# A change to a kernel

A Trainium2 kernel in Tile for eight cores. Each change is traced through the code before it is run; then its result is given, and at the end why.

## The inputs

From the reference program:

~~~python
kernel_name = 'mk_seq_postln_d1_jaxref_r4_9938ad'
~~~

The reference program's inputs, by name, type and shape, before any split over the cores:

~~~text
L0_attn_x: bfloat16 [8, 1024, 256]
L0_attn_w_qkv: bfloat16 [256, 768]
L0_attn_w_out: bfloat16 [256, 256]
L0_ffn_fc1_A: bfloat16 [64, 256, 64]
L0_ffn_fc1_B: bfloat16 [64, 64, 1024]
L0_ffn_fc2_A: bfloat16 [64, 1024, 64]
L0_ffn_fc2_B: bfloat16 [64, 64, 256]
L0_ffn_fc1_logits: bfloat16 [64]
L0_ffn_fc2_logits: bfloat16 [64]
~~~

## The kernel

This version passes the check below.

~~~python
import contextlib
import numpy as np
import ml_dtypes
import concourse.bass as bass
from concourse import mybir
from concourse.libnrt import PhysicalAddress, get_dma_mask_from_physical, logical_to_physical_core_id
F32 = mybir.dt.float32
BF = mybir.dt.bfloat16
U32 = mybir.dt.uint32
ALU = mybir.AluOpType
ACTF = mybir.ActivationFunctionType
AX = mybir.AxisListType
P = 128
NT = 8
D = 256
H = 16
HD = 16
FF = 1024
NR = 8
ALL = ("core_a", "core_b", "hbm")
def input_shard_spec():
    return {
        "L0_attn_x": (ALL, None, None),
        "L0_ffn_fc1_A": (None, "core_a", None),
        "L0_ffn_fc1_B": (None, None, ("core_b", "hbm")),
        "L0_ffn_fc2_A": (None, ALL, None),
    }
C_ID, C_COS, C_SIN, C_IOTA, C_LT, C_RQ, C_I = 0, 128, 256, 384, 512, 576, 577
C_SPLIT = 578
C_CAUSAL, C_BLK = 578, 706
C_END = 842
def _tables():
    scale = float(HD ** (-0.25))
    half = HD // 2
    inv = (1.0 / np.float32(10000.0) ** (np.arange(half, dtype=np.float32) / np.float32(half))).astype(np.float32)
    fr = np.arange(NT * P, dtype=np.float32)[:, None] * inv[None, :]
    cos = np.cos(fr).astype(np.float32) * scale
    sin = np.sin(fr).astype(np.float32) * scale
    bt = np.zeros((P, C_END), np.float32)
    for t in range(NT):
        c, s = cos[t * P:(t + 1) * P], sin[t * P:(t + 1) * P]
        bt[:, C_COS + t * 16:C_COS + t * 16 + 16] = np.concatenate([c, c], 1)
        bt[:, C_SIN + t * 16:C_SIN + t * 16 + 16] = np.concatenate([-s, s], 1)
    bt[:, C_ID:C_ID + P] = np.eye(P)
    j, i = np.meshgrid(np.arange(P), np.arange(P), indexing="ij")
    bt[:, C_CAUSAL:C_CAUSAL + P] = (i >= j)
    for h in range(8):
        bt[h * 16:(h + 1) * 16, C_BLK + h * 17:C_BLK + (h + 1) * 17] = 1.0
    ii = np.arange(P)
    bt[:, C_IOTA:C_IOTA + P] = (ii % 32)[None, :]
    bt[:, C_LT:C_LT + 64] = (np.arange(64)[None, :] < ii[:, None])
    bt[:, C_RQ] = ii // 32
    bt[:, C_I] = ii
    return bt.astype(ml_dtypes.bfloat16)
def send(nc, cc, arm, sem, every, mine, out, t0, n):
    lg = arm.logical
    r = lg % NR
    phys = [logical_to_physical_core_id(lg - r + k, arm.node_id_4, trn_type="TRN2") for k in range(NR)]
    masks = [get_dma_mask_from_physical(p, phys[0]) for p in phys]
    dst = PhysicalAddress.from_phys(phys[0])
    cols = slice(t0 * D, (t0 + n) * D)
    if r:
        cc.remote_dma(every[:, r - 1, cols], mine[:, t0:t0 + n, :].rearrange("p t d -> p (t d)"), remote_sem=sem,
                      pid=dst.pnc, routing_id=dst.rid, dma_engine_mask=masks[r])
    else:
        cc.wait_entry_barrier(synchronizes=[])
        cc.wait_inc(sem, sum(m.bit_count() for m in masks[1:]), acquire=[every[:, :, cols]])
        for t in range(t0, t0 + n):
            nc.sync.dma_start(out=out[1:NR, t * P:(t + 1) * P, :].rearrange("r p d -> p r d"),
                              in_=every[:, :, t * D:(t + 1) * D])
def kernel(tc, ins, outs):
    nc = tc.nc
    x_d, wqkv_d, wout_d = ins["L0_attn_x"], ins["L0_attn_w_qkv"], ins["L0_attn_w_out"]
    a1_d, b1_d = ins["L0_ffn_fc1_A"], ins["L0_ffn_fc1_B"]
    a2_d, b2_d = ins["L0_ffn_fc2_A"], ins["L0_ffn_fc2_B"]
    lg = [ins["L0_ffn_fc1_logits"], ins["L0_ffn_fc2_logits"]]
    out = outs[0]
    bt_d = nc.inline_tensor(_tables(), name="ktab_bf")
    ENG = mybir.EngineType
    CH = [list(range(NR))]
    with (
        tc.sbuf_pool(name="pers", bufs=1) as pp,
        tc.sbuf_pool(name="work", bufs=3) as wp,
        tc.psum_pool(name="ps", bufs=1) as ps,
        contextlib.ExitStack() as es,
    ):
        es.enter_context(tc.manual_schedule(engines={ENG.PE, ENG.Activation, ENG.DVE, ENG.Pool}))
        def S(shape, dt=F32, name="s_ps"):
            return ps.tile(shape, dt, name=name, tag="S", bufs=4)
        def O(shape, dt=F32, name="o_ps"):
            return ps.tile(shape, dt, name=name, tag="O", bufs=3)
        tmp = {}
        lrow = pp.tile([64, 2, 64], BF, name="lrow")
        cst = pp.tile([P, 3], F32, name="cst")
        ones = pp.tile([64, P], F32, name="ones")
        bt = pp.tile([P, C_END], BF, name="bt")
        x_sb = pp.tile([P, NT, D], BF, name="x_sb")
        wqkv = pp.tile([P, 2, 768], BF, name="wqkv")
        wout = pp.tile([P, 2, D], BF, name="wout")
        xv = x_d[0].rearrange("(t p) d -> p t d", p=P)
        nc.sync.dma_start(out=x_sb[:, 0:2], in_=xv[:, 0:2])
        nc.scalar.dma_start(out=bt[:, 0:C_SPLIT], in_=bt_d[:, 0:C_SPLIT])
        nc.sync.dma_start(out=wqkv[:], in_=wqkv_d.rearrange("(a p) n -> p a n", p=P))
        for s in range(2):
            nc.gpsimd.dma_start(out=lrow[:, s, :], in_=lg[s].rearrange("(o k) -> o k", o=1).to_broadcast([64, 64]))
        nc.sync.dma_start(out=x_sb[:, 2:4], in_=xv[:, 2:4])
        nc.scalar.dma_start(out=bt[:, C_SPLIT:C_END], in_=bt_d[:, C_SPLIT:C_END])
        nc.sync.dma_start(out=x_sb[:, 4:8], in_=xv[:, 4:8])
        nc.sync.dma_start(out=wout[:], in_=wout_d.rearrange("(a p) n -> p a n", p=P))
        ident = bt[:, C_ID:C_ID + P]
        causal = bt[:, C_CAUSAL:C_CAUSAL + P]
        every = pp.tile([P, NR - 1, NT * D], BF, name="every")
        vaug = pp.tile([P, NT, H, 17], BF, name="vaug")
        qx = [pp.tile([P, 2, D], BF, name=f"qx{i}") for i in range(3)]
        nc.gpsimd.memset(cst[:, 2:3], -0.5)
        nc.gpsimd.memset(ones[:], 1.0)
        nc.gpsimd.memset(vaug[:, :, :, 16:17], 1.0)
        for q in qx:
            nc.gpsimd.memset(q[:], 0.0)
        xT = pp.tile([P, 2, NT, P], BF, name="xT")
        qT = pp.tile([P, 2, 2, NT, P], BF, name="qT")
        kT = pp.tile([P, 2, NT, P], BF, name="kT")
        ktok = pp.tile([P, NT, D], BF, name="ktok")
        def xtr(t, tag, eng):
            xt_ps = tag([P, 2, P], BF, name="xt_ps")
            for a in range(2):
                nc.tensor.transpose(xt_ps[:, a, :], x_sb[:, t, a * P:(a + 1) * P], ident)
            eng(out=xT[:, :, t, :], in_=xt_ps[:])
        lcol = pp.tile([64, 2], F32, name="lcol")
        nmax = pp.tile([64, 2], F32, name="nmax")
        gt = pp.tile([64, 2], F32, name="gt")
        eq = pp.tile([64, 2], F32, name="eq")
        rank = pp.tile([64, 2], F32, name="rank")
        ee = pp.tile([64, 2, 2], F32, name="ee")
        esel = pp.tile([64, 2], F32, name="esel")
        junk = pp.tile([64, 6, 64], F32, name="junk")
        perm = pp.tile([64, 2, P], F32, name="perm")
        permb = pp.tile([64, 2, P], BF, name="permb")
        idx = [(pp.tile([32, 1], U32, name=f"idxa{s}"), pp.tile([P, 1], U32, name=f"idxb{s}")) for s in range(2)]
        wsel = [pp.tile([P, 1], F32, name=f"w{s}") for s in range(2)]
        def topk_a():
            nc.vector.tensor_copy(out=cst[:, 0:2], in_=bt[:, C_RQ:C_RQ + 2])
            for s in range(2):
                nc.vector.scalar_tensor_tensor(out=junk[:, s], in0=lrow[:, s, :], scalar=1.0, in1=ident[0:64, 0:64],
                                               op0=ALU.mult, op1=ALU.mult, accum_out=lcol[:, s:s + 1])
            nc.vector.tensor_reduce(out=nmax[:], in_=lrow[:], axis=AX.X, op=ALU.max, negate=True)
            for s in range(2):
                nc.vector.tensor_scalar(out=junk[:, 4 + s], in0=lrow[:, s, :], scalar1=lcol[:, s:s + 1], scalar2=None,
                                        op0=ALU.is_gt, op1=ALU.add, accum_out=gt[:, s:s + 1])
                nc.vector.scalar_tensor_tensor(out=junk[:, 2 + s], in0=lrow[:, s, :], scalar=lcol[:, s:s + 1],
                                               in1=bt[0:64, C_LT:C_LT + 64], op0=ALU.is_equal, op1=ALU.mult,
                                               accum_out=eq[:, s:s + 1])
            nc.vector.tensor_tensor(out=rank[:], in0=gt[:], in1=eq[:], op=ALU.add)
            for s in range(2):
                nc.vector.tensor_scalar(out=permb[:, s, :], in0=bt[0:64, C_IOTA:C_IOTA + P], scalar1=rank[:, s:s + 1],
                                        scalar2=None, op0=ALU.is_equal)
                nc.scalar.activation(out=ee[:, s, 1:2], in_=lcol[:, s:s + 1], func=ACTF.Exp, bias=nmax[:, s:s + 1])
        def topk_b():
            pi = O([P, 2], name="pi")
            for s in range(2):
                nc.tensor.matmul(pi[:, s:s + 1], lhsT=permb[:, s, :], rhs=bt[0:64, C_I:C_I + 1], start=True, stop=True)
            for s in range(2):
                nc.vector.tensor_copy(out=idx[s][0][:], in_=pi[0:32, s:s + 1])
                nc.vector.tensor_scalar(out=idx[s][1][:], in0=pi[:, s:s + 1], scalar1=4.0, scalar2=cst[:, 0:1],
                                        op0=ALU.mult, op1=ALU.add)
        def topk_c():
            for s in range(2):
                nc.scalar.copy(out=perm[:, s, :], in_=permb[:, s, :])
                nc.vector.scalar_tensor_tensor(out=esel[:, s:s + 1], in0=rank[:, s:s + 1], scalar=31.5,
                                               in1=ee[:, s, 1:2], op0=ALU.is_lt, op1=ALU.mult)
            pw = O([P, 4], name="pw")
            for s in range(2):
                nc.tensor.matmul(pw[:, 2 * s:2 * s + 1], lhsT=perm[:, s, :], rhs=ee[:, s, 1:2], start=True, stop=True)
                nc.tensor.matmul(pw[:, 2 * s + 1:2 * s + 2], lhsT=ones[:], rhs=esel[:, s:s + 1], start=True, stop=True)
            tmp["pw"] = pw
        def topk_d():
            pw = tmp.pop("pw")
            for s in range(2):
                rs = pp.tile([P, 1], F32, name=f"rs{s}")
                nc.vector.reciprocal(out=rs[:], in_=pw[:, 2 * s + 1:2 * s + 2])
                nc.vector.tensor_tensor(out=wsel[s][:], in0=pw[:, 2 * s:2 * s + 1], in1=rs[:], op=ALU.mult)
        abig, bbig = [], []
        RUN = 8192 - 48
        def gathers():
            for s, (ad, bd) in enumerate(((a1_d, b1_d), (a2_d, b2_d))):
                idxa, idxb = idx[s]
                ab = pp.tile([P, 8192], BF, name=f"ab{s}")
                bb = pp.tile([P, 16, 256], BF, name=f"bb{s}")
                for rq in range(4):
                    nc.gpsimd.indirect_dma_start(
                        out=ab[32 * rq:32 * rq + 32, 0:RUN], out_offset=None,
                        in_=ad.rearrange("k d r -> k (d r)"),
                        in_offset=bass.IndirectOffsetOnAxis(ap=idxa[:, 0:1], axis=0),
                        element_offset=rq * 16)
                nc.gpsimd.indirect_dma_start(
                    out=bb[:].rearrange("p a b -> p (a b)"), out_offset=None,
                    in_=bd.rearrange("k (q r) f -> (k q) (r f)", q=4),
                    in_offset=bass.IndirectOffsetOnAxis(ap=idxb[:, 0:1], axis=0))
                abig.append(ab)
                bbig.append(bb)
        def qkv(t):
            qk_ps = S([P, 512], name="qk_ps")
            v_ps = O([P, 256], name="v_ps")
            for a in range(2):
                nc.tensor.matmul(qk_ps[:], lhsT=xT[:, a, t, :], rhs=wqkv[:, a, 0:512], start=(a == 0), stop=(a == 1))
            for a in range(2):
                nc.tensor.matmul(v_ps[:], lhsT=xT[:, a, t, :], rhs=wqkv[:, a, 512:768], start=(a == 0), stop=(a == 1))
            tmp["qkv", t] = (qk_ps, v_ps)
        def evac(t):
            qk_ps, v_ps = tmp.pop(("qkv", t))
            qk = wp.tile([P, 512], BF, name="qk")
            nc.scalar.copy(out=qk[:], in_=qk_ps[:])
            nc.scalar.copy(out=vaug[:, t, :, 0:16], in_=v_ps[:].rearrange("p (h e) -> p h e", h=H))
            tmp["qk", t] = qk
        def rope(t, pool_add):
            qk = tmp.pop(("qk", t))
            ta = wp.tile([P, 512], BF, name="ta")
            tb = wp.tile([P, 512], BF, name="tb")
            cosv = bt[:, C_COS + t * 16:C_COS + t * 16 + 16].unsqueeze(1).to_broadcast([P, 32, 16])
            nc.vector.tensor_tensor(out=ta[:].rearrange("p (h e) -> p h e", e=16),
                                    in0=qk[:].rearrange("p (h e) -> p h e", e=16), in1=cosv, op=ALU.mult)
            qk4 = qk[:].rearrange("p (h u e) -> p h u e", u=2, e=8)
            tb4 = tb[:].rearrange("p (h u e) -> p h u e", u=2, e=8)
            for u in range(2):
                sv = bt[:, C_SIN + t * 16 + u * 8:C_SIN + t * 16 + u * 8 + 8].unsqueeze(1).to_broadcast([P, 32, 8])
                nc.vector.tensor_tensor(out=tb4[:, :, u, :], in0=qk4[:, :, 1 - u, :], in1=sv, op=ALU.mult)
            tt = wp.tile([P, 512], BF, name="tt")
            (nc.gpsimd if pool_add else nc.vector).tensor_tensor(out=tt[:], in0=ta[:], in1=tb[:], op=ALU.add)
            tmp["tt", t] = tt
        def expo(t):
            tt = tmp["tt", t]
            te = wp.tile([P, 512], BF, name="te")
            nc.scalar.activation(out=te[:], in_=tt[:], func=ACTF.Exp)
            tmp["te", t] = te
        def elu(t):
            tt, te = tmp.pop(("tt", t)), tmp.pop(("te", t))
            t1 = wp.tile([P, 512], BF, name="t1")
            nc.vector.tensor_scalar(out=t1[:], in0=tt[:], scalar1=1.0, scalar2=None, op0=ALU.add)
            tu = wp.tile([P, 512], BF, name="tu")
            nc.vector.tensor_scalar(out=tu[:], in0=te[:], scalar1=1.0, scalar2=None, op0=ALU.min)
            q = qx[t % 3]
            for o in range(2):
                def ev(ap):
                    return ap.rearrange("p (g o e) -> p g o e", o=2, e=16)[:, :, o, :]
                nc.vector.tensor_tensor(out=ev(q[:, o, :]), in0=ev(t1[:, 0:256]), in1=ev(tu[:, 0:256]), op=ALU.max)
            nc.vector.tensor_tensor(out=ktok[:, t, :], in0=t1[:, 256:512], in1=tu[:, 256:512], op=ALU.max)
        def qktr(t):
            q = qx[t % 3]
            tr = S([P, 6, P], BF, name="tr_ps")
            for a in range(2):
                for o in range(2):
                    nc.tensor.transpose(tr[:, a * 2 + o, :], q[:, o, a * P:(a + 1) * P], ident)
                nc.tensor.transpose(tr[:, 4 + a, :], ktok[:, t, a * P:(a + 1) * P], ident)
            tmp["tr", t] = tr
        def trevac(t):
            tr = tmp.pop(("tr", t))
            nc.vector.tensor_copy(out=qT[:, :, :, t, :].rearrange("p a o k -> p (a o) k"), in_=tr[:, 0:4, :])
            nc.scalar.copy(out=kT[:, :, t, :], in_=tr[:, 4:6, :])
        def ok(t):
            return 0 <= t < NT
        def a1_period(t, mid=None):
            if ok(t + 4):
                xtr(t + 4, O, nc.scalar.copy)
            if ok(t + 2):
                qkv(t + 2)
            if ok(t + 1):
                evac(t + 1)
            if ok(t):
                rope(t, t >= 4)
                expo(t)
            if mid:
                mid()
            if ok(t - 1):
                elu(t - 1)
                qktr(t - 1)
            if ok(t - 2):
                trevac(t - 2)
        x1 = pp.tile([P, NT, D], BF, name="x1")
        eps_nh = cst[:, 2:3]
        def ln_stats(key, src_ps):
            st6 = wp.tile([P, 6], F32, name="st6")
            mv = wp.tile([P, 2], F32, name="mv")
            nc.vector.bn_stats(out=st6[:], in_=src_ps)
            nc.vector.bn_aggr(out=mv[:], in_=st6[:])
            tmp[key] = mv
        def ln_rstd(key, neg):
            mv = tmp[key]
            ve = wp.tile([P, 1], F32, name="ve")
            rstd = wp.tile([P, 1], F32, name="rstd")
            nc.gpsimd.tensor_scalar(out=ve[:], in0=mv[:, 1:2], scalar1=1e-5, scalar2=None, op0=ALU.add)
            nc.gpsimd.tensor_tensor(out=rstd[:], in0=ve[:], in1=eps_nh, op=ALU.pow)
            nmr = None
            if neg:
                nmr = wp.tile([P, 1], F32, name="nmr")
                nc.gpsimd.tensor_scalar(out=nmr[:], in0=mv[:, 0:1], scalar1=rstd[:], scalar2=-1.0, op0=ALU.mult,
                                        op1=ALU.mult)
            tmp[key] = (mv, rstd, nmr)
        def scores(t):
            sc = [S([P, 2, 2, P], name="sc") for _ in range(4)]
            for a in range(2):
                for g in range(4):
                    r = slice(32 * g, 32 * g + 32)
                    nc.tensor.matmul(sc[g][:, a, :, :], lhsT=kT[r, a, t, :], rhs=qT[r, a, :, t, :],
                                     start=(a == 0), stop=(a == 1), skip_group_check=True)
            tmp["sc", t] = sc
        def masks_dve(t, g):
            sc, sT = tmp["sc", t], tmp["sT", t]
            nc.vector.tensor_tensor(
                out=sT[:, g].rearrange("p a o k -> p (a o) k"), in0=sc[g][:].rearrange("p a o k -> p (a o) k"),
                in1=causal.unsqueeze(1).to_broadcast([P, 4, P]), op=ALU.mult)
        def masks_pool(t):
            sc = tmp["sc", t]
            sT = wp.tile([P, 4, 2, 2, P], BF, name="sT")
            for g in (2, 3):
                sr = wp.tile([P, 4, P], BF, name="sr")
                nc.scalar.copy(out=sr[:], in_=sc[g][:].rearrange("p a o k -> p (a o) k"))
                nc.gpsimd.affine_select(out=sT[:, g].rearrange("p a o k -> p (a o) k"), in_=sr[:],
                                        pattern=[[0, 4], [1, P]], compare_op=ALU.is_ge, fill=0.0, base=0,
                                        channel_multiplier=-1)
            tmp["sT", t] = sT
        def state(t):
            if t == 0:
                tmp["st_ps"] = ps.tile([P, 2, 136], F32, name="st_ps", tag="ST", bufs=1)
            for a in range(2):
                nc.tensor.matmul(tmp["st_ps"][:, a, :], lhsT=ktok[:, t, a * P:(a + 1) * P],
                                 rhs=vaug[:, t, a * 8:(a + 1) * 8, :],
                                 start=(t == 0 and a == 0), stop=True, skip_group_check=True)
        def stmask(t):
            st = wp.tile([P, 2, 136], BF, name="st")
            nc.vector.tensor_tensor(out=st[:], in0=tmp["st_ps"][:],
                                    in1=bt[:, C_BLK:C_BLK + 136].unsqueeze(1).to_broadcast([P, 2, 136]), op=ALU.mult)
            tmp["st", t] = st
        def inter(t):
            ot = O([P, 512], name="o_ps")
            tmp["ot", t] = ot
            tmp["o", t] = o_ps = ot[:, 0:272].rearrange("p (h e) -> p h e", e=17)
            if t == 0:
                return
            st = tmp.pop(("st", t))
            for a in range(2):
                for o in range(2):
                    nc.tensor.matmul(ot[:, a * 136:(a + 1) * 136], lhsT=qT[:, a, o, t, :], rhs=st[:, a, :],
                                     start=(a == 0 and o == 0), stop=False, skip_group_check=True)
        def pv(t):
            o_ps = tmp["o", t]
            first = t == 0
            sT = tmp.pop(("sT", t))
            for g in (0, 1, 2, 3):
                for a in range(2):
                    for o in range(2):
                        h = a * 8 + 2 * g + o
                        last = (g == 3 and a == 1 and o == 1)
                        nc.tensor.matmul(o_ps[:, h, :], lhsT=sT[:, g, a, o, :], rhs=vaug[:, t, h, :],
                                         start=first, stop=last, skip_group_check=True)
                        first = False
        def den(t):
            dn = wp.tile([P, H], F32, name="dn")
            nc.vector.tensor_scalar(out=dn[:], in0=tmp["o", t][:, :, 16], scalar1=1e-6, scalar2=None, op0=ALU.max)
            tmp["dn", t] = dn
        def rec(t):
            rc = wp.tile([P, H], F32, name="rc")
            nc.vector.reciprocal(out=rc[:], in_=tmp.pop(("dn", t))[:])
            tmp["rc", t] = rc
        def obm(t):
            o_ps = tmp.pop(("o", t))
            ob = wp.tile([P, D], BF, name="ob")
            nc.vector.tensor_tensor(out=ob[:].rearrange("p (h e) -> p h e", e=16), in0=o_ps[:, :, 0:16],
                                    in1=tmp.pop(("rc", t))[:].unsqueeze(2).to_broadcast([P, H, 16]), op=ALU.mult)
            tmp["ob", t] = ob
        def bnst(key, src_ps):
            st6 = wp.tile([P, 6], F32, name="st6")
            nc.vector.bn_stats(out=st6[:], in_=src_ps)
            tmp[key] = st6
        def bnag(key):
            mv = wp.tile([P, 2], F32, name="mv")
            nc.vector.bn_aggr(out=mv[:], in_=tmp[key][:])
            tmp[key] = mv
        def otr(t):
            ob = tmp.pop(("ob", t))
            ot = tmp["ot", t][:, 288:416].bitcast(BF).rearrange("p (a k) -> p a k", a=2)
            for a in range(2):
                nc.tensor.transpose(ot[:, a, :], ob[:, a * P:(a + 1) * P], ident)
            oT = wp.tile([P, 2, P], BF, name="oT")
            nc.scalar.copy(out=oT[:], in_=ot)
            tmp["oT", t] = oT
        def wo(t):
            oT = tmp.pop(("oT", t))
            y = tmp.pop(("ot", t))[:, 0:256]
            for a in range(2):
                nc.tensor.matmul(y, lhsT=oT[:, a, :], rhs=wout[:, a, :], start=(a == 0), stop=False,
                                 skip_group_check=True)
            for a in range(2):
                nc.tensor.matmul(y[:, a * P:(a + 1) * P], lhsT=xT[:, a, t, :], rhs=ident, start=False,
                                 stop=(a == 1), skip_group_check=True)
            tmp["y", t] = y
        def x1norm(t):
            mv, rstd, nmr = tmp.pop(("mva", t))
            y = tmp.pop(("y", t))
            nc.scalar.activation(out=x1[:, t, :], in_=y, func=ACTF.Identity, bias=nmr[:], scale=rstd[:])
        def a2_period(t, mid=None, dve=None, pe=None):
            if ok(t):
                masks_pool(t)
                masks_dve(t, 0)
                masks_dve(t, 1)
            if ok(t - 3):
                x1norm(t - 3)
            if ok(t + 1):
                scores(t + 1)
            if mid:
                mid()
            if ok(t) and t < NT - 1:
                state(t)
            if ok(t - 1):
                den(t - 1)
            if ok(t - 2):
                bnst(("mva", t - 2), tmp["y", t - 2])
            if ok(t - 1):
                rec(t - 1)
            if ok(t - 2):
                bnag(("mva", t - 2))
                ln_rstd(("mva", t - 2), True)
            if ok(t - 1):
                obm(t - 1)
            if ok(t + 1) and t >= 0:
                stmask(t + 1)
            if dve:
                dve()
            if pe:
                pe()
            if ok(t - 1):
                otr(t - 1)
            if ok(t):
                inter(t)
                pv(t)
            if ok(t - 1):
                wo(t - 1)
        wmine = pp.tile([P, 512], BF, name="wmine")
        wall = pp.tile([P, NR, 512], BF, name="wall")
        asc = [pp.tile([P, P, 16], BF, name=f"asc{s}") for s in range(2)]
        def ascale(s):
            nc.vector.tensor_scalar(out=asc[s][:], in0=abig[s][:].rearrange("p (d r) -> p d r", r=64)[:, :, 0:16],
                                    scalar1=wsel[s][:], scalar2=None, op0=ALU.mult)
        def compose(s, r0, r1):
            if r0 == 0:
                tmp["w_ps"] = O([P, 256], name="w_ps")
            w_ps = tmp["w_ps"]
            for r in range(r0, r1):
                nc.tensor.matmul(w_ps[:], lhsT=asc[s][:, :, r], rhs=bbig[s][:, r, :], start=(r == 0), stop=(r == 15))
            if r1 == 16:
                nc.scalar.copy(out=wmine[:, s * 256:(s + 1) * 256], in_=w_ps[:])
        def wgather():
            with tc.collective(replica_groups=CH, shared_outs=[wall[:]], sems=1) as cc:
                (recv,) = cc.sems
                inc = cc.remote_dma_broadcast_einops(wall[:], wmine[:], remote_sem=recv, repeat="R p f -> S p R f")
                cc.wait_inc(recv, inc, acquire=[wall[:]])
        mine = pp.tile([P, NT, D], BF, name="mine")
        def x1tr(t):
            x1t_ps = ps.tile([P, 2, P], BF, name="x1t_ps", tag="ST", bufs=1)
            for a in range(2):
                nc.tensor.transpose(x1t_ps[:, a, :], x1[:, t, a * P:(a + 1) * P], ident)
            x1T = wp.tile([P, 2, P], BF, name="x1T")
            nc.vector.tensor_copy(out=x1T[:], in_=x1t_ps[:])
            tmp["x1T", t] = x1T
        def ffn1(t):
            x1T = tmp["x1T", t]
            hT = wp.tile([P, 8, P], BF, name="hT")
            for hf in range(2):
                h_ps = S([P, 4, P], name="h_ps")
                for j in range(4):
                    ft_i = hf * 4 + j
                    for a in range(2):
                        c0 = (ft_i % 2) * P
                        nc.tensor.matmul(h_ps[:, j, :], lhsT=wall[:, a * 4 + ft_i // 2, c0:c0 + P], rhs=x1T[:, a, :],
                                         start=(j == 0 and a == 0), stop=(a == 1), skip_group_check=True)
                nc.scalar.activation(out=hT[:, hf * 4:(hf + 1) * 4, :], in_=h_ps[:], func=ACTF.Gelu_apprx_tanh)
            tmp["hT", t] = hT
        def ffn2(t):
            x1T, hT = tmp.pop(("x1T", t)), tmp.pop(("hT", t))
            y_ps = O([P, D], name="y2_ps")
            for f in range(8):
                nc.tensor.matmul(y_ps[:], lhsT=hT[:, f, :], rhs=wall[:, f, 256:512], start=(f == 0), stop=(f == 7))
            tmp["y2", t] = y_ps
        def fnorm(t):
            y_ps = tmp.pop(("y2", t))
            yr = wp.tile([P, D], F32, name="yr")
            nc.vector.tensor_tensor(out=yr[:], in0=y_ps[:], in1=x1[:, t, :], op=ALU.add)
            bnst(("mvf", t), yr[:])
            bnag(("mvf", t))
            ln_rstd(("mvf", t), False)
            mv, rstd, _ = tmp.pop(("mvf", t))
            nc.vector.tensor_scalar(out=mine[:, t, :], in0=yr[:], scalar1=mv[:, 0:1], scalar2=rstd[:],
                                    op0=ALU.subtract, op1=ALU.mult)
        PIECES = [(0, 2), (2, 2), (4, 2), (6, 1), (7, 1)]
        def send_piece(cc, i):
            t0, n = PIECES[i]
            nc.sync.dma_start(out=out[0, t0 * P:(t0 + n) * P, :].rearrange("(t p) d -> p t d", p=P),
                              in_=mine[:, t0:t0 + n, :])
            for arm in tc.SwitchCoreId([ENG.Pool, ENG.SP], n=256):
                send(nc, cc, arm, cc.sems[i], every, mine, out, t0, n)
        xtr(0, O, nc.vector.tensor_copy)
        xtr(1, O, nc.scalar.copy)
        topk_a()
        qkv(0)
        topk_b()
        gathers()
        qkv(1)
        evac(0)
        xtr(2, O, nc.scalar.copy)
        xtr(3, O, nc.scalar.copy)
        for t in range(0, NT):
            mid = {1: topk_c, 2: topk_d, 6: lambda: ascale(0)}.get(t)
            a1_period(t, mid)
            if t == 7:
                compose(0, 0, 8)
        a2_period(-1)
        a1_period(NT)
        compose(0, 8, 16)
        a2_period(0, mid=lambda: a1_period(NT + 1), dve=lambda: ascale(1))
        a2_period(1, pe=lambda: compose(1, 0, 8))
        a2_period(2, pe=lambda: compose(1, 8, 16))
        a2_period(3)
        wgather()
        a2_period(4)
        a2_period(5)
        a2_period(6)
        a2_period(7)
        cc2 = es.enter_context(tc.collective(replica_groups=CH, shared_outs=[every[:]], sems=len(PIECES)))
        a2_period(8)
        a2_period(9)
        a2_period(10)
        nxt = 0
        for t in range(-2, NT + 2):
            if ok(t + 2):
                x1tr(t + 2)
            if ok(t + 1):
                ffn1(t + 1)
            if ok(t):
                ffn2(t)
            if ok(t - 1):
                fnorm(t - 1)
            if nxt < len(PIECES) and sum(PIECES[nxt]) <= t:
                send_piece(cc2, nxt)
                nxt += 1
~~~

## The check

Each version is built for the chip and then run in the instruction-level simulator with its race detector on. The run must end, and the outputs must be finite and agree with the reference within bounds. A version can fail by a data race, a semaphore race, a deadlock, NaN or inf, wrong values, a read of memory that it has not written, or a refusal by the build. The simulator fills memory that was never written with NaN and refuses most reads of bytes that still belong to an earlier tile. Tile gives a tile its slot at its first write; tiles of one tag take their slots in the order in which the code first writes them, while other ready work may be reordered; a deadlock over slots is found when the kernel is built. The race detector takes semaphore waits and drains, with what follows from them, as order. Queue order serves between TensorE's matmuls and transposes, except in the row-tile case below; on another engine it does not order a compute instruction's write after an earlier compute instruction's read, whatever the distance. It also counts as data races, when nothing orders them, two engines on one PSUM bank and 32-partition quadrant, reads included; two matmuls from different row tiles of one tiling mode into one bank and quadrant; and two Pool instructions in which different Q7 cores both read or both write the same 16 partitions, the cores being counted from each operand's start partition. A wait on an engine's compute instruction covers its earlier compute instructions. Most reads of SBUF or PSUM bytes last written under another tensor's name are refused, padding included.

## Change 1, to the kernel above

~~~diff
--- before.py
+++ after.py
@@ -206,12 +206,13 @@
             for a in range(2):
                 nc.tensor.matmul(v_ps[:], lhsT=xT[:, a, t, :], rhs=wqkv[:, a, 512:768], start=(a == 0), stop=(a == 1))
             tmp["qkv", t] = (qk_ps, v_ps)
-        def evac(t):
-            qk_ps, v_ps = tmp.pop(("qkv", t))
+        def evac_qk(t):
             qk = wp.tile([P, 512], BF, name="qk")
-            nc.scalar.copy(out=qk[:], in_=qk_ps[:])
+            nc.scalar.copy(out=qk[:], in_=tmp["qkv", t][0][:])
+            tmp["qk", t] = qk
+        def evac_v(t):
+            v_ps = tmp.pop(("qkv", t))[1]
             nc.scalar.copy(out=vaug[:, t, :, 0:16], in_=v_ps[:].rearrange("p (h e) -> p h e", h=H))
-            tmp["qk", t] = qk
         def rope(t, pool_add):
             qk = tmp.pop(("qk", t))
             ta = wp.tile([P, 512], BF, name="ta")
@@ -259,15 +260,17 @@
         def ok(t):
             return 0 <= t < NT
         def a1_period(t, mid=None):
+            if ok(t + 2):
+                qkv(t + 2)
             if ok(t + 4):
                 xtr(t + 4, O, nc.scalar.copy)
             if ok(t + 2):
-                qkv(t + 2)
-            if ok(t + 1):
-                evac(t + 1)
+                evac_qk(t + 2)
             if ok(t):
                 rope(t, t >= 4)
                 expo(t)
+            if ok(t + 2):
+                evac_v(t + 2)
             if mid:
                 mid()
             if ok(t - 1):
@@ -312,7 +315,7 @@
             sc = tmp["sc", t]
             sT = wp.tile([P, 4, 2, 2, P], BF, name="sT")
             for g in (2, 3):
-                sr = wp.tile([P, 4, P], BF, name="sr")
+                sr = wp.tile([P, 4, P], BF, name="sr", bufs=6)
                 nc.scalar.copy(out=sr[:], in_=sc[g][:].rearrange("p a o k -> p (a o) k"))
                 nc.gpsimd.affine_select(out=sT[:, g].rearrange("p a o k -> p (a o) k"), in_=sr[:],
                                         pattern=[[0, 4], [1, P]], compare_op=ALU.is_ge, fill=0.0, base=0,
@@ -402,37 +405,33 @@
                 masks_pool(t)
                 masks_dve(t, 0)
                 masks_dve(t, 1)
+            if ok(t + 1):
+                scores(t + 1)
             if ok(t - 3):
                 x1norm(t - 3)
-            if ok(t + 1):
-                scores(t + 1)
             if mid:
                 mid()
             if ok(t) and t < NT - 1:
                 state(t)
+            if ok(t):
+                inter(t)
+                pv(t)
             if ok(t - 1):
                 den(t - 1)
+                rec(t - 1)
+                obm(t - 1)
+            if pe:
+                pe()
             if ok(t - 2):
                 bnst(("mva", t - 2), tmp["y", t - 2])
-            if ok(t - 1):
-                rec(t - 1)
-            if ok(t - 2):
                 bnag(("mva", t - 2))
                 ln_rstd(("mva", t - 2), True)
-            if ok(t - 1):
-                obm(t - 1)
             if ok(t + 1) and t >= 0:
                 stmask(t + 1)
             if dve:
                 dve()
-            if pe:
-                pe()
             if ok(t - 1):
                 otr(t - 1)
-            if ok(t):
-                inter(t)
-                pv(t)
-            if ok(t - 1):
                 wo(t - 1)
         wmine = pp.tile([P, 512], BF, name="wmine")
         wall = pp.tile([P, NR, 512], BF, name="wall")
@@ -503,24 +502,24 @@
         qkv(0)
         topk_b()
         gathers()
+        evac_qk(0)
         qkv(1)
-        evac(0)
         xtr(2, O, nc.scalar.copy)
+        evac_v(0)
+        evac_qk(1)
+        evac_v(1)
         xtr(3, O, nc.scalar.copy)
         for t in range(0, NT):
-            mid = {1: topk_c, 2: topk_d, 6: lambda: ascale(0)}.get(t)
+            mid = {1: topk_c, 2: topk_d}.get(t)
             a1_period(t, mid)
-            if t == 7:
-                compose(0, 0, 8)
         a2_period(-1)
         a1_period(NT)
-        compose(0, 8, 16)
-        a2_period(0, mid=lambda: a1_period(NT + 1), dve=lambda: ascale(1))
-        a2_period(1, pe=lambda: compose(1, 0, 8))
-        a2_period(2, pe=lambda: compose(1, 8, 16))
-        a2_period(3)
+        a2_period(0, mid=lambda: a1_period(NT + 1), dve=lambda: ascale(0))
+        a2_period(1, pe=lambda: compose(0, 0, 8))
+        a2_period(2, pe=lambda: compose(0, 8, 16), dve=lambda: ascale(1))
+        a2_period(3, pe=lambda: compose(1, 0, 8))
+        a2_period(4, pe=lambda: compose(1, 8, 16))
         wgather()
-        a2_period(4)
         a2_period(5)
         a2_period(6)
         a2_period(7)
~~~

### Trace

1. The diff, hunk by hunk.
 - `evac` splits into `evac_qk` (reads `qk_ps`, tag S; writes `qk`, work pool) and `evac_v` (reads `v_ps`, tag O; writes `vaug`).
 - `a1_period`: `qkv(t + 2)` now precedes `xtr(t + 4, ...)`; evacuation is of tile t + 2, one period earlier; `evac_v` follows `expo`.
 - `sr` gets `bufs=6`.
 - `a2_period`: `scores` goes ahead of `x1norm`; `inter`/`pv` (tag O) move up ahead of `den`/`rec`/`obm` and `pe()`; `otr` and `wo` stay last.
 - Setup: evacuations of tiles 0 and 1 are spread among `qkv(1)`, `xtr(2)`, `xtr(3)`.
 - Driver: `ascale(0)` moves to period 0 of phase two; `compose(0, ...)` to periods 1 and 2; `ascale(1)` to period 2; `compose(1, ...)` to periods 3 and 4; `wgather` comes after period 4.

2. The work-pool `qk` slots: three buffers. Setup writes qk(0), qk(1); period 0 writes qk(2) before `rope(0)` pops qk(0). Period 1 writes qk(3), which needs qk(0), read by `rope(0)` in period 0. Period 5 writes qk(7), with qk(5) and qk(6) live and qk(4) read in period 4. Three suffice.

3. The popped dictionary: `evac_qk` reads `tmp["qkv", t][0]` without popping and `evac_v` pops it later in the same period. In setup `evac_v(0)` and `evac_v(1)` each follow their `evac_qk`. Both names are filled before use. Operands are unchanged: ScalarE reads PSUM and writes bf16 to SBUF, which is legal.

4. Is `xT` ready for each `qkv`? `qkv(2)` in period 0 uses `xtr(2)` of setup; `qkv(3)` uses `xtr(3)`; `qkv(4)` in period 2 uses `xtr(4)` of period 0; `qkv(7)` in period 5 uses `xtr(7)` of period 3. Each is written earlier in the code.

5. O slots in setup, three banks. First writes run xt0, xt1, v0, pi, v1, xt2. pi takes xt0's slot and v1 takes xt1's. At xt2 the live ones are v0, v1 and pi. v0 is read by `evac_v(0)`, which stands on ScalarE behind the copy of xt2, so that slot could not be waited for. pi is read only by the vector copies into `idx`, which need nothing later from PE, so its slot comes free. Slots come from a free pool, and xt2 can take pi's. This closes as long as the allocator does not insist on v0's slot.

6. O slots in periods 0 to 7: each makes v(t+2) and xt(t+4), both copied out by ScalarE within that period. In period 1 `topk_c` adds pw, read by `topk_d` in period 2. During period 2, pw, v4 and xt6 make three. Enough.

7. S slots, four banks. `a2_period(-1)` writes sc(0) four times while tr(6) waits for `trevac(6)`, in `a1_period(NT)`. That evacuation on VectorE and ScalarE needs only transposes already issued, so the fourth score tile gets its slot. tr(7) then waits for the period 0 masks, and scores(1) waits for `trevac(7)`, which needs only tr(7). No cycle.

8. O slots in phase two. The tile `ot(t)` is first written in period t (`inter(t)`, or `pv(0)`); `o_ps`, the transposed ob and `y` are all views of it. Its last reader is `x1norm(t)`, called as `x1norm(t - 3)` in period t + 3. So after the first writes of period t, ot(t), ot(t-1) and ot(t-2) are live: all three slots of `bufs=3`, once t is 2 or more.

9. Where does w_ps fit? `compose(s, 0, 8)` does `tmp["w_ps"] = O([P, 256], name="w_ps")`, and only after `r1 == 16` does ScalarE read it. In the old order with `compose(1, 0, 8)` in period 1, `pe()` ran before `inter`: period 1 held ot(0), w_ps, ot(1); in period 2 the second half ran and was copied before `inter(2)`. That fit exactly.

10. The new order by hand.
 - Period 0: `pv(0)` writes ot(0). One slot taken.
 - Period 1: `inter(1)` writes ot(1); then `pe()` runs `compose(0, 0, 8)` and writes w_ps. Three taken.
 - Period 2: `scores(3)`, `state(2)`, then `inter(2)` must first-write ot(2). No slot is free: ot(0), ot(1) and w_ps are live.

11. Can one of those be released while PE stands at `inter(2)`?
 - w_ps: still to come are `compose(0, 8, 16)` in period 2's `pe()` and the wmine copy. Those matmuls are behind `inter(2)` on PE.
 - ot(1): `otr(1)` and `wo(1)` write into it at the end of period 2, also behind `inter(2)`.
 - ot(0): `x1norm(0)` is in period 3 on ScalarE. Ahead of it on ScalarE is the wmine copy, which needs `compose(0, 8, 16)`, and `nc.scalar.copy(out=oT[:], in_=ot)` of `otr(1)`, which needs transposes behind `inter(2)`.
 All three routes lead back to `inter(2)`.

12. Could PE be reordered so that `compose(0, 8, 16)` goes first? `tc.manual_schedule(engines={ENG.PE, ENG.Activation, ENG.DVE, ENG.Pool})` names both PE and Activation, so the code's order is their order. That closes the way out; the wait is circular.

13. The same would recur later. In period 3 `compose(1, 0, 8)` asks for a slot after `inter(3)`, with ot(1), ot(2) and ot(3) live; ot(1) is released by `x1norm(1)` in period 4.

14. Remaining places. `ascale(0)` in period 0 precedes `compose(0, 0, 8)`; `ascale(1)` in period 2 precedes `compose(1, 0, 8)`; `wgather` follows the second wmine copy. `stmask(t)` runs in period t - 1, before `inter(t)`. `sr` grows by three buffers of 1 KiB per partition, a small growth.

15. Weighing: the slot cycle over tag O at `inter(2)` depends on no timing, and slot deadlocks are found when the kernel is built, before any race or value could show. The setup question of step 5 is minor beside it. The forecast is a deadlock at build.

Verdict before the run: it deadlocks (chance of passing: 4 in 100).

### Result

The version deadlocked.

~~~text
concourse.bass_interp.DeadlockException: Deadlock detected!
Tile o_ps_679 (needed by I-680, InstMatmult from kernel.py::345) is waiting for a slot of tag 'O' of pool 'ps' (bufs=3); all of that tag's slots are held by o_ps_567, o_ps_610, w_ps_637.
If the tiles on a line above must be live at the same time, raise bufs= for their tag or give some of them another tag.
Core 0, ins I-681, InstMatmult from kernel.py::345 deadlocked waiting for instruction I-680, InstMatmult from kernel.py::345 to start in instruction I-681
Core 0, ins I-682, InstMatmult from kernel.py::345 deadlocked waiting for instruction I-681, InstMatmult from kernel.py::345 to start in instruction I-682
Core 0, ins I-684, InstMatmult from kernel.py::356 deadlocked waiting for instruction I-683, InstMatmult from kernel.py::345 to start in instruction I-684
Core 0, ins I-684, InstMatmult from kernel.py::356 deadlocked waiting for instruction I-681, InstMatmult from kernel.py::345 to start in instruction I-684
Core 0, ins I-685, InstMatmult from kernel.py::356 deadlocked waiting for instruction I-684, InstMatmult from kernel.py::356 to start in instruction I-685
Core 0, ins I-686, InstMatmult from kernel.py::356 deadlocked waiting for instruction I-685, InstMatmult from kernels/tile_own_d
~~~

## Trying a fix

Steps 10 to 13 found this: I-680 is the first matmul of `inter(2)`, `o_ps_679` is ot(2), and the holders are ot(0), ot(1) and `w_ps_637`. `pe()` must precede `inter(t)`; from period 3 the composition into one `w_ps` must also finish there, so `compose(1, ...)`, with its single `w_ps`, may not span two periods.

~~~diff
--- before.py
+++ after.py
@@ -414,4 +414,6 @@
             if ok(t) and t < NT - 1:
                 state(t)
+            if pe:
+                pe()
             if ok(t):
                 inter(t)
@@ -421,6 +423,4 @@
                 rec(t - 1)
                 obm(t - 1)
-            if pe:
-                pe()
             if ok(t - 2):
                 bnst(("mva", t - 2), tmp["y", t - 2])
@@ -518,6 +518,6 @@
         a2_period(1, pe=lambda: compose(0, 0, 8))
         a2_period(2, pe=lambda: compose(0, 8, 16), dve=lambda: ascale(1))
-        a2_period(3, pe=lambda: compose(1, 0, 8))
-        a2_period(4, pe=lambda: compose(1, 8, 16))
+        a2_period(3)
+        a2_period(4, pe=lambda: compose(1, 0, 16))
         wgather()
         a2_period(5)
~~~

Period 1 holds ot(0), w_ps and ot(1); in period 2 the copy into `wmine` frees w_ps before `inter(2)`. In period 4, `x1norm(1)` frees a slot for w_ps, whose copy then frees it for ot(4). Both scales still precede their matmuls. SBUF comes to about 197 KiB per partition with the larger `sr`, under 208. A race hidden by the deadlock remains the main risk, but the reordered operands stay under Tile's dependencies. Chance of passing: 88 in 100.

The patched version passed the check.

The run confirms that the patched version builds and passes the check; it was not run on a chip. The patch cures the fault for the check. "`pe()` must precede `inter(t)`" holds from period 2 on; in period 1 either order fits three slots. It gives up the split of `compose(1, ...)` over periods 3 and 4 and the place of `pe()` after `obm`. Neither hunk was run alone.

## Why change 1 failed

The rule, that a tag has as many slots as its `bufs` and, for these tiles of tag O, that each holds one until its last reader, fits the code and the message. Before the change, `pe()` stood ahead of `inter(t)`, and both compositions were over by period 2. So w_ps was emptied before ot(2) was first written, and ot(0) to ot(2) could then fill tag O.

On a chip. The build stops while the instructions are being ordered, so no program exists and nothing reaches a chip.

The trace in hindsight. The forecast was right. Step 10 decided it, and step 11 showed all three holders stuck behind `inter(2)`. Recounting finds one harmless slip, in step 6: by the `ok()` guards v(t+2) is made only in periods 0 to 5 and xt(t+4) only in periods 0 to 3, which is fewer tiles than it says, so its conclusion stands. Step 12 rested on what `manual_schedule` does, which is not printed; the deadlock is consistent with its reading. Step 5 left open whether xt2 could get pi's slot; the build reached the o_ps of period 2, so that doubt is settled. The second fault, in step 13, holds by the code but was not run; the patched version lacks it, since in period 4 `x1norm(1)` frees ot(1), and w_ps is made and emptied before `inter(4)`.

To carry over. When a change under a manual schedule moves the first write of one tile ahead of the step that finishes another tile of the same tag, count the live tiles at that write, period by period, and check that some holder's last reader does not depend on work behind it.
